# A change to a kernel

A Trainium2 kernel in Tile for eight cores. Each change is traced through the code before it is run; then its result is given, and at the end why.

## The inputs

From the reference program:

~~~python
kernel_name = 'mk_flamingo_gated_d1_seqx_r4_f8da83'
~~~

The reference program's inputs, by name, type and shape, before any split over the cores:

~~~text
x: bfloat16 [64, 128, 256]
ctx_1024: bfloat16 [64, 128, 256]
g_xattn: bfloat16 [1]
g_ffn: bfloat16 [1]
L0_ffn_w_router: bfloat16 [256, 16]
L0_ffn_b_router: bfloat16 [16]
L0_ffn_w1: bfloat16 [1024, 256]
L0_ffn_b1: bfloat16 [1024]
L0_ffn_w2: bfloat16 [256, 1024]
L0_ffn_b2: bfloat16 [256]
~~~

## The kernel

This version passes the check below.

~~~python
import numpy as np
from concourse import bass, mybir
from concourse.libnrt import get_dma_mask_from_physical, logical_to_physical_core_id, PhysicalAddress
BF = mybir.dt.bfloat16
F32 = mybir.dt.float32
ALU = mybir.AluOpType
AF = mybir.ActivationFunctionType
ENG = mybir.EngineType
NB, S, D, H, NH, NE = 8, 128, 256, 1024, 16, 16
NC = 8
BIG = -1.0e30
def input_shard_spec():
    sh = (("core_a", "core_b", "hbm"), None, None)
    return {"x": sh, "ctx_1024": sh}
def _consts(nc):
    import ml_dtypes
    ident = np.eye(128, dtype=np.float32)
    p = np.arange(128)
    par = np.stack([(p // 16) % 2 == 0, (p // 16) % 2 == 1], axis=1).astype(np.float32)
    ind = np.zeros((16, H), np.float32)
    for e in range(NE):
        ind[e, 64 * e:64 * (e + 1)] = 1.0
    return (
        nc.inline_tensor(ident.astype(ml_dtypes.bfloat16), "ident_c"),
        nc.inline_tensor(par, "par_c"),
        nc.inline_tensor(ind.astype(ml_dtypes.bfloat16), "ind_c"),
    )
def kernel(tc, ins, outs):
    nc = tc.nc
    out = outs[0]
    x_d, c_d = ins["x"], ins["ctx_1024"]
    ident_d, par_d, ind_d = _consts(nc)
    with (
        tc.sbuf_pool(name="const", bufs=1) as cp,
        tc.sbuf_pool(name="work", bufs=3) as wp,
        tc.sbuf_pool(name="pt", bufs=3) as ptp,
        tc.psum_pool(name="ps", bufs=2) as sp,
        tc.psum_pool(name="pm", bufs=1) as mp,
    ):
        ident = cp.tile([128, 128], BF, name="ident")
        par = cp.tile([128, 2], F32, name="par")
        ind = cp.tile([128, H], BF, name="ind")
        mks = [cp.tile([128, 128], BF, name=f"mk{i}") for i in range(3)]
        xt = [cp.tile([128, 2, D], BF, name=f"x{i}") for i in range(4)]
        vt = [cp.tile([128, 2, D + 16], BF, name=f"v{i}") for i in range(4)]
        w1n = cp.tile([128, 8, D], BF, name="w1n")
        w2n = cp.tile([128, 2, H], BF, name="w2n")
        wr = cp.tile([128, 2, NE], BF, name="wr")
        br = cp.tile([128, NE], BF, name="br")
        b2 = cp.tile([128, D], BF, name="b2")
        g = cp.tile([128, 2], BF, name="g")
        xv = x_d[:, :, :].rearrange("b s d -> s b d")
        cv = c_d[:, :, :].rearrange("b s d -> s b d")
        w1v = ins["L0_ffn_w1"][:, :].rearrange("(c p) d -> p c d", p=128)
        nc.scalar.dma_start(out=w1n[:, 0:4, :], in_=w1v[:, 0:4, :])
        nc.scalar.preload_act_table_set("natural_log_exp_and_others")
        nc.sync.dma_start(out=xt[0][:, 0, :], in_=xv[:, 0, :])
        nc.sync.dma_start(out=ident[:], in_=ident_d[:, :])
        nc.sync.dma_start(out=vt[0][:, 0, 0:D], in_=cv[:, 0, :])
        nc.sync.dma_start(out=xt[0][:, 1, :], in_=xv[:, 1, :])
        nc.sync.dma_start(out=par[:], in_=par_d[:, :])
        nc.sync.dma_start(out=w1n[:, 4:8, :], in_=w1v[:, 4:8, :])
        nc.sync.dma_start(out=vt[0][:, 1, 0:D], in_=cv[:, 1, :])
        nc.sync.dma_start(out=xt[1][:], in_=xv[:, 2:4, :])
        nc.sync.dma_start(out=w2n[:], in_=ins["L0_ffn_w2"][:, :].rearrange("(c p) h -> p c h", p=128))
        nc.gpsimd.memset(ind[:], 0.0)
        for i in range(4):
            nc.gpsimd.memset(vt[i][:, :, D:D + 16], 1.0)
        nc.gpsimd.dma_start(out=g[:, 0:1], in_=ins["g_xattn"][:].unsqueeze(0).to_broadcast([128, 1]))
        nc.gpsimd.dma_start(out=g[:, 1:2], in_=ins["g_ffn"][:].unsqueeze(0).to_broadcast([128, 1]))
        nc.gpsimd.dma_start(out=wr[:], in_=ins["L0_ffn_w_router"][:, :].rearrange("(c p) e -> p c e", p=128))
        nc.gpsimd.dma_start(out=b2[:], in_=ins["L0_ffn_b2"][:].unsqueeze(0).to_broadcast([128, D]))
        nc.sync.dma_start(out=vt[1][:, :, 0:D], in_=cv[:, 2:4, :])
        nc.sync.dma_start(out=xt[2][:], in_=xv[:, 4:6, :])
        nc.sync.dma_start(out=ind[1:17, :], in_=ind_d[:, :])
        nc.sync.dma_start(out=ind[0:1, :], in_=ins["L0_ffn_b1"][:].unsqueeze(0))
        nc.sync.dma_start(out=br[:], in_=ins["L0_ffn_b_router"][:].unsqueeze(0).to_broadcast([128, NE]))
        nc.sync.dma_start(out=vt[2][:, :, 0:D], in_=cv[:, 4:6, :])
        nc.sync.dma_start(out=xt[3][:], in_=xv[:, 6:8, :])
        nc.sync.dma_start(out=vt[3][:, :, 0:D], in_=cv[:, 6:8, :])
        tg = cp.tile([128, 2], F32, name="tg")
        eps = cp.tile([128, 1], F32, name="eps")
        ones = cp.tile([128, 128], BF, name="ones")
        wrf = cp.tile([128, 2, NE], F32, name="wrf")
        wrh = cp.tile([128, 2, 2, NE], BF, name="wrh")
        w1T = cp.tile([128, 2, H], BF, name="w1T")
        w2T = cp.tile([128, 8, D], BF, name="w2T")
        recv = cp.tile([128, NC, NB, D], BF, name="recv")
        yo = [cp.tile([128, D], BF, name=f"yo{b}") for b in range(NB)]
        mv1 = [cp.tile([128, 2, 2], F32, name=f"mv1_{i}") for i in range(4)]
        nm1 = [cp.tile([128, 2], F32, name=f"nm1_{i}") for i in range(4)]
        rs1 = [cp.tile([128, 2], F32, name=f"rs1_{i}") for i in range(4)]
        xh = [cp.tile([128, D], BF, name=f"xh{b}") for b in range(NB)]
        bank = {"o": "a", "tx": "a", "lp": "a", "mT": "c", "hp0": "b", "tq": "b", "hp1": "c", "y": "d"}
        def mtile(name, tag=None):
            return mp.tile([128, 512], F32, name=name, tag=tag or bank[name])
        def mtile_bf(name, tag=None):
            return mp.tile([128, 1024], BF, name=name, tag=tag or bank[name])
        def X(b):
            return xt[b // 2][:, b % 2, :]
        def V(b):
            return vt[b // 2][:, b % 2, :]
        st = {}
        def ln1_stats_v(i, js=(0, 1)):
            for j in js:
                s6 = wp.tile([128, 6], F32, name="s6")
                nc.vector.bn_stats(s6[:], xt[i][:, j, :])
                nc.vector.bn_aggr(mv1[i][:, j, :], s6[:])
            w = slice(js[0], js[-1] + 1)
            nc.vector.tensor_scalar(nm1[i][:, w], mv1[i][:, w, 0], -1.0, None, ALU.mult)
        def ln1_stats_a(i, js=(0, 1)):
            w = slice(js[0], js[-1] + 1)
            nc.scalar.activation(rs1[i][:, w], mv1[i][:, w, 1], AF.Ln, bias=eps[:])
            nc.scalar.activation(rs1[i][:, w], rs1[i][:, w], AF.Exp, scale=-0.5)
        def ln1_stats(i, js=(0, 1)):
            ln1_stats_v(i, js)
            ln1_stats_a(i, js)
        def mvn(v):
            if ("mvn", v) not in st:
                st["mvn", v] = wp.tile([128, 2, 2], F32, name="mvn")
            return st["mvn", v]
        def ln1_next(b):
            s6 = wp.tile([128, 6], F32, name="s6")
            nc.vector.bn_stats(s6[:], X(b))
            yield
            mv = mvn(b - 4)
            nc.vector.bn_aggr(mv[:, 1, :], s6[:])
            yield
            nm = wp.tile([128, 1], F32, name="nmn")
            nc.vector.tensor_scalar(nm[:], mv[:, 1, 0:1], -1.0, None, ALU.mult)
            st["nm", b] = nm
            yield
        def ln1_apply(b, eng):
            i, j = b // 2, b % 2
            if b >= 4:
                eng.tensor_scalar(xh[b][:], X(b), st.pop(("nm", b))[:], st.pop(("rs", b))[:], ALU.add, ALU.mult)
                return
            eng.tensor_scalar(xh[b][:], X(b), nm1[i][:, j:j + 1], rs1[i][:, j:j + 1], ALU.add, ALU.mult)
        def T_pe(b):
            p = mtile_bf("tq")
            for c in range(2):
                nc.tensor.transpose(p[:, 128 * c:128 * c + 128], xh[b][:, 128 * c:128 * c + 128], ident[:])
            for c in range(2):
                nc.tensor.transpose(p[:, 256 + 128 * c:384 + 128 * c], V(b)[:, 128 * c:128 * c + 128], ident[:])
            st["tq", b] = p
        def T_ev(b):
            p = st.pop(("tq", b))
            kT = wp.tile([128, 2, 128], BF, name="kT")
            qT = wp.tile([128, 2, 2, 128], BF, name="qT")
            pq = p[:, 0:256].rearrange("p (c q) -> p c q", c=2)
            nc.vector.tensor_scalar(qT[:, :, 0, :], pq, par[:, 0:1], None, ALU.mult)
            yield
            nc.vector.tensor_scalar(qT[:, :, 1, :], pq, par[:, 1:2], None, ALU.mult)
            yield
            nc.vector.tensor_copy(kT[:], p[:, 256:512].rearrange("p (c q) -> p c q", c=2))
            st["qk", b] = (qT, kT)
            yield
        def S_pe(b):
            qT, kT = st.pop(("qk", b))
            ss = [sp.tile([128, 8, 128], F32, name="s") for _ in range(2)]
            for c in range(2):
                for t in range(2):
                    for g2 in range(2):
                        r = 32 * (2 * t + g2)
                        nc.tensor.matmul(
                            ss[t][:, 4 * g2 + 2 * c:4 * g2 + 2 * c + 2, :],
                            lhsT=kT[r:r + 32, c, :], rhs=qT[r:r + 32, c, :, :],
                            start=True, stop=True, tile_position=(r, 0))
            for t in range(2):
                st["s", b, t] = ss[t]
        def S_exp(b, t):
            P = ptp.tile([128, 8, 128], BF, name=f"P{t}")
            nc.scalar.activation(P[:], st.pop(("s", b, t))[:], AF.Exp, scale=0.25)
            st["P", b, t] = P
        def S_mask(b, t):
            P = st["P", b, t]
            nc.gpsimd.affine_select(out=P[:], in_=P[:], pattern=[[0, 8], [1, 128]], compare_op=ALU.is_ge,
                                    fill=0.0, base=0, channel_multiplier=-1)
        def PV_pe(b, t):
            if t == 0:
                st["o", b] = mtile("o")
            o = st["o", b]
            P = st.pop(("P", b, t))
            for i in range(8):
                g2, c, eo = (i >> 2) & 1, (i >> 1) & 1, i & 1
                h = 8 * c + 2 * (2 * t + g2) + eo
                rhs = V(b)[:, 16 * h:D + 16].rearrange("p (n d) -> p n d", d=16)[:, ::(16 - h), :]
                nc.tensor.matmul(o[:, 32 * h:32 * h + 32], lhsT=P[:, i, :], rhs=rhs, start=True, stop=True)
        def PV_ev(b):
            o = st.pop(("o", b))
            ov = o[:].rearrange("p (h n d) -> p h n d", h=16, n=2)
            a = wp.tile([128, D], BF, name="a")
            rd = wp.tile([128, 16, 1], F32, name="rd")
            nc.vector.reciprocal(rd[:], ov[:, :, 1, 0:1])
            yield
            nc.vector.scalar_tensor_tensor(a[:].rearrange("p (h d) -> p h d", h=16), ov[:, :, 0, :], tg[:, 0:1],
                                           rd[:].to_broadcast([128, 16, 16]), ALU.mult, ALU.mult)
            yield
            x1 = wp.tile([128, D], BF, name="x1")
            nc.vector.tensor_tensor(x1[:], a[:], X(b), ALU.add)
            st["x1", b] = [x1]
            yield
            s6 = wp.tile([128, 6], F32, name="s6f")
            mv = mvn(b)
            nc.vector.bn_stats(s6[:], x1[:])
            yield
            nc.vector.bn_aggr(mv[:, 0, :], s6[:])
            st["x1", b] += [mv]
            yield
            x1b = wp.tile([128, D], BF, name="x1b")
            nc.vector.tensor_tensor(x1b[:], x1[:], b2[:], ALU.add)
            st["x1b", b] = x1b
            yield
        def PV_rs(b):
            mv = st["x1", b][1]
            n = 2 if b + 4 < NB else 1
            lnv = wp.tile([128, 2], F32, name="lnv")
            rr = wp.tile([128, 2], F32, name="rr")
            r2g = wp.tile([128, 1], F32, name="r2g")
            mk = mks[b % 3]
            nc.scalar.activation(lnv[:, 0:n], mv[:, 0:n, 1], AF.Ln, bias=eps[:])
            nc.scalar.activation(rr[:, 0:n], lnv[:, 0:n], AF.Exp, scale=-0.5)
            r2 = rr[:, 0:1]
            if n == 2:
                st["rs", b + 4] = rr[:, 1:2]
            st["x1", b] += [r2, mk, r2g]
            yield
            nc.scalar.activation(mk[:, 0:1], lnv[:, 0:1], AF.Exp, scale=0.5)
            nc.scalar.activation(mk[:, 32:33], mv[:, 0, 0:1], AF.Copy)
            nc.scalar.activation(r2g[:], rr[:, 0:1], AF.Copy, scale=tg[:, 1:2])
            yield
        def X_pe(b):
            x1 = st["x1", b][0]
            p = mtile_bf("tx")
            for c in range(2):
                nc.tensor.transpose(p[:, 128 * c:128 * c + 128], x1[:, 128 * c:128 * c + 128], ident[:])
            st["tx", b] = p
        def X_ev(b):
            xT = wp.tile([128, 2, 128], BF, name="xT")
            nc.vector.tensor_copy(xT[:], st.pop(("tx", b))[:, 0:256].rearrange("p (c q) -> p c q", c=2))
            st["xT", b] = xT
        def R_pe(b):
            xT = st["xT", b]
            lp = mtile("lp")
            for c in range(2):
                for l in range(2):
                    nc.tensor.matmul(lp[:, 0:16], lhsT=xT[:, c, :], rhs=wrh[:, l, c, :], start=(c + l == 0),
                                     stop=(c + l == 2))
            st["lp", b] = lp
        def R_ev(b):
            _, _, r2, mk, _ = st["x1", b]
            lg = wp.tile([128, 16], F32, name="lg")
            nc.vector.scalar_tensor_tensor(lg[:], st.pop(("lp", b))[:, 0:16], r2, br[:], ALU.mult, ALU.add)
            yield
            m8 = wp.tile([128, 8], F32, name="m8")
            nc.vector.max(m8[:], lg[:])
            yield
            nc.vector.tensor_scalar(mk[:, 1:17], lg[:], m8[:, 3:4], BIG, ALU.is_lt, ALU.mult)
            yield
        def M_pe(b):
            p = mtile_bf("mT")
            nc.tensor.transpose(p[:, 0:128], st["x1", b][3][:], ident[:])
            st["mT", b] = p
        def M_ev(b):
            mT = wp.tile([128, 128], BF, name="mTs")
            nc.vector.tensor_copy(mT[:], st.pop(("mT", b))[:, 0:128])
            st["mTs", b] = mT
        def F1_pe(b, half, jjs=(0, 1, 2, 3)):
            xT, mT = st["xT", b], st["mTs", b]
            if jjs[0] == 0:
                st["hp", b, half] = mtile(f"hp{half}")
            hp = st["hp", b, half]
            for jj in jjs:
                j = 4 * half + jj
                for c in range(2):
                    nc.tensor.matmul(hp[:, 128 * jj:128 * jj + 128], lhsT=w1T[:, c, 128 * j:128 * j + 128],
                                     rhs=xT[:, c, :], start=(c == 0), stop=False)
                nc.tensor.matmul(hp[:, 128 * jj:128 * jj + 128], lhsT=ind[:, 128 * j:128 * j + 128], rhs=mT[:],
                                 start=False, stop=True)
        def F1_ev(b, half):
            hT = wp.tile([128, 4, 128], BF, name=f"hT{half}")
            nc.scalar.activation(hT[:], st.pop(("hp", b, half))[:].rearrange("p (j q) -> p j q", j=4), AF.Relu)
            st["hT", b, half] = hT
        def F2_pe(b, half):
            if half == 0:
                st["y", b] = mtile("y")
            hT = st.pop(("hT", b, half))
            for jj in range(4):
                j = 4 * half + jj
                nc.tensor.matmul(st["y", b][:, 0:256], lhsT=hT[:, jj, :], rhs=w2T[:, j, :], start=(j == 0), stop=(j == 7))
        def F2_ev(b):
            _, _, _, _, r2g = st.pop(("x1", b))
            nc.vector.scalar_tensor_tensor(yo[b][:], st.pop(("y", b))[:, 0:256], r2g[:], st.pop(("x1b", b))[:], ALU.mult, ALU.add)
        def W1(k):
            p = mtile_bf("tw", "cd"[k])
            for c in range(2):
                for j in range(4):
                    nc.tensor.transpose(p[:, 512 * c + 128 * j:512 * c + 128 * j + 128],
                                        w1n[:, 4 * k + j, 128 * c:128 * c + 128], ident[:])
            yield
            nc.vector.tensor_copy(w1T[:, :, 512 * k:512 * k + 512], p[:].rearrange("p (c h) -> p c h", c=2))
            yield
        def W2(j2):
            p = mtile_bf("tw", "c")
            for jj in range(4):
                j = 4 * j2 + jj
                for c in range(2):
                    nc.tensor.transpose(p[:, 256 * jj + 128 * c:256 * jj + 128 * c + 128],
                                        w2n[:, c, 128 * j:128 * j + 128], ident[:])
            yield
            dst, src = w2T[:, 4 * j2:4 * j2 + 4, :], p[:].rearrange("p (j d) -> p j d", j=4)
            nc.scalar.copy(dst, src)
            yield
        def WS(k):
            p = mtile("ws", "d")
            for c in range(2):
                nc.tensor.matmul(p[:], lhsT=ones[:], rhs=w1T[:, c, 512 * k:512 * k + 512], start=(c == 0),
                                 stop=(c == 1))
            yield
            nc.scalar.activation(ind[32:33, 512 * k:512 * k + 512], p[32:33, :], AF.Copy, scale=-256.0)
            yield
        def WR():
            p = mtile("wc", "d")
            for c in range(2):
                nc.tensor.matmul(p[:, 0:16], lhsT=ones[:], rhs=wr[:, c, :], start=(c == 0), stop=(c == 1))
            yield
            for c in range(2):
                nc.vector.tensor_tensor(wrf[:, c, :], wr[:, c, :], p[:, 0:16], ALU.subtract)
            nc.vector.tensor_copy(wrh[:, 0, :, :], wrf[:])
            nc.vector.tensor_tensor(wrh[:, 1, :, :], wrf[:], wrh[:, 0, :, :], ALU.subtract)
            yield
        def gates():
            nc.vector.tensor_scalar(tg[:], tg[:], 1.0, None, ALU.add)
            nc.vector.reciprocal(tg[:], tg[:])
            nc.vector.tensor_scalar(tg[:], tg[:], -2.0, 1.0, ALU.mult, ALU.add)
        ovw = out[:, :, :].rearrange("(r b) s d -> s r b d", r=NC)
        phys = [logical_to_physical_core_id(n) for n in range(128)]
        def send(b):
            for arm in tc.SwitchCoreId([ENG.Pool, ENG.SP], n=128):
                r = arm.logical % 8
                root = phys[arm.logical - r]
                if r:
                    pa = PhysicalAddress.from_phys(root)
                    cc.remote_dma(recv[:, r, b, :], yo[b][:], remote_sem=cc.sems[b], pid=pa.pnc,
                                  routing_id=pa.rid, dma_engine_mask=get_dma_mask_from_physical(int(arm), root))
                else:
                    if b == 0:
                        cc.wait_entry_barrier(synchronizes=[])
                    nc.sync.dma_start(out=ovw[:, 0, b, :], in_=yo[b][:])
                    inc = sum(bin(get_dma_mask_from_physical(phys[arm.logical + q], root)).count("1")
                              for q in range(1, 8))
                    cc.wait_inc(cc.sems[b], inc, acquire=[recv[:, 1:8, b, :]])
                    nc.sync.dma_start(out=ovw[:, 1:8, b, :], in_=recv[:, 1:8, b, :])
        with tc.collective(replica_groups=[list(range(8))], shared_outs=[recv[:]], sems=NB) as cc:
            with tc.manual_schedule(engines={ENG.PE, ENG.Activation, ENG.DVE, ENG.Pool}):
                nc.vector.memset(eps[:], 1e-5)
                for m in mks:
                    nc.gpsimd.memset(m[:], 0.0)
                nc.vector.memset(ones[:], 1.0 / 256)
                def go(g, n=9):
                    for _ in range(n):
                        if next(g, 1):
                            break
                w10, w11, w20, w21, ws0, ws1, wc = W1(0), W1(1), W2(0), W2(1), WS(0), WS(1), WR()
                w10, w11, w20, w21, ws0, ws1, wc = W1(0), W1(1), W2(0), W2(1), WS(0), WS(1), WR()
                ln1_stats(0, (0,))
                ln1_apply(0, nc.vector)
                ln1_stats(0, (1,))
                T_pe(0)
                go(w10, 1)
                go(T_ev(0))
                ln1_apply(1, nc.vector)
                go(w10, 1)
                S_pe(0)
                S_exp(0, 0)
                S_mask(0, 0)
                nc.scalar.activation(tg[:], g[:], AF.Exp, scale=2.0)
                S_exp(0, 1)
                S_mask(0, 1)
                T_pe(1)
                go(w11, 1)
                go(T_ev(1))
                gates()
                go(w11, 1)
                S_pe(1)
                S_exp(1, 0)
                ln1_stats(1)
                ln1_apply(2, nc.gpsimd)
                S_mask(1, 0)
                S_exp(1, 1)
                ln1_apply(3, nc.gpsimd)
                S_mask(1, 1)
                go(ws0)
                PV_pe(0, 0)
                PV_pe(0, 1)
                go(wc, 1)
                go(w20)
                T_pe(2)
                pv = PV_ev(0)
                te = T_ev(2)
                ln = ln1_next(4)
                go(pv, 1)
                go(ln, 1)
                go(pv, 1)
                go(ln, 1)
                go(pv, 1)
                go(ln, 1)
                go(wc, 1)
                X_pe(0)
                go(pv, 1)
                X_ev(0)
                go(pv, 1)
                go(te)
                go(ws1)
                go(w21)
                S_pe(2)
                rs = PV_rs(0)
                go(rs, 1)
                R_pe(0)
                re = R_ev(0)
                S_exp(2, 0)
                S_mask(2, 0)
                go(re, 1)
                T_pe(3)
                te = T_ev(3)
                go(rs, 1)
                S_exp(2, 1)
                go(te, 1)
                go(re, 1)
                go(te, 1)
                go(re, 1)
                go(te, 1)
                M_pe(0)
                M_ev(0)
                nc.vector.tensor_scalar(b2[:], b2[:], tg[:, 1:2], None, ALU.mult)
                go(pv)
                go(ln1_next(5))
                for v in range(1, NB + 1):
                    hv, hs, ht = v < NB, v + 2 < NB, v + 3 < NB
                    pv = te = re = rs = iter(())
                    if hv:
                        PV_pe(v, 0)
                        PV_pe(v, 1)
                        pv = PV_ev(v)
                    go(pv, 3)
                    F1_pe(v - 1, 0)
                    F1_ev(v - 1, 0)
                    if v + 3 < NB:
                        ln1_apply(v + 3, nc.gpsimd)
                    if v + 1 < NB:
                        S_mask(v + 1, 1)
                    if v >= 3:
                        send(v - 3)
                    if hs:
                        S_pe(v + 2)
                    F1_pe(v - 1, 1, (0, 1))
                    if not hs:
                        F1_pe(v - 1, 1, (2, 3))
                    if hv:
                        X_pe(v)
                        go(pv, 2)
                        if v == 1:
                            go(ln1_next(6))
                            go(ln1_next(7))
                        X_ev(v)
                        rs = PV_rs(v)
                        go(rs, 1)
                    if hs:
                        F1_pe(v - 1, 1, (2, 3))
                    else:
                        F2_pe(v - 1, 0)
                    F1_ev(v - 1, 1)
                    go(rs, 1)
                    if hs:
                        S_exp(v + 2, 0)
                        S_mask(v + 2, 0)
                        S_exp(v + 2, 1)
                    if ht:
                        T_pe(v + 3)
                        te = T_ev(v + 3)
                    if hv:
                        R_pe(v)
                        re = R_ev(v)
                    go(te, 1)
                    go(re, 1)
                    go(te, 1)
                    go(re, 1)
                    go(te, 1)
                    go(re, 1)
                    go(pv)
                    if hs:
                        F2_pe(v - 1, 0)
                    F2_pe(v - 1, 1)
                    if hv:
                        M_pe(v)
                        M_ev(v)
                    F2_ev(v - 1)
                send(NB - 2)
                send(NB - 1)
~~~

## The check

Each version is built for the chip and then run in the instruction-level simulator with its race detector on. The run must end, and the outputs must be finite and agree with the reference within bounds. A version can fail by a data race, a semaphore race, a deadlock, NaN or inf, wrong values, a read of memory that it has not written, or a refusal by the build. The simulator fills memory that was never written with NaN and refuses most reads of bytes that still belong to an earlier tile. Tile gives a tile its slot at its first write; tiles of one tag take their slots in the order in which the code first writes them, while other ready work may be reordered; a deadlock over slots is found when the kernel is built. The race detector takes semaphore waits and drains, with what follows from them, as order. Queue order serves between TensorE's matmuls and transposes, except in the row-tile case below; on another engine it does not order a compute instruction's write after an earlier compute instruction's read, whatever the distance. It also counts as data races, when nothing orders them, two engines on one PSUM bank and 32-partition quadrant, reads included; two matmuls from different row tiles of one tiling mode into one bank and quadrant; and two Pool instructions in which different Q7 cores both read or both write the same 16 partitions, the cores being counted from each operand's start partition. A wait on an engine's compute instruction covers its earlier compute instructions. Most reads of SBUF or PSUM bytes last written under another tensor's name are refused, padding included.

## Change 1, to the kernel above

~~~diff
--- before.py
+++ after.py
@@ -309,7 +309,10 @@
                                         w2n[:, c, 128 * j:128 * j + 128], ident[:])
             yield
             dst, src = w2T[:, 4 * j2:4 * j2 + 4, :], p[:].rearrange("p (j d) -> p j d", j=4)
-            nc.scalar.copy(dst, src)
+            if j2 == 0:
+                nc.scalar.copy(dst, src)
+            else:
+                nc.vector.tensor_copy(dst, src)
             yield
         def WS(k):
             p = mtile("ws", "d")
@@ -320,7 +323,7 @@
             nc.scalar.activation(ind[32:33, 512 * k:512 * k + 512], p[32:33, :], AF.Copy, scale=-256.0)
             yield
         def WR():
-            p = mtile("wc", "d")
+            p = mtile("wc", "b")
             for c in range(2):
                 nc.tensor.matmul(p[:, 0:16], lhsT=ones[:], rhs=wr[:, c, :], start=(c == 0), stop=(c == 1))
             yield
@@ -384,16 +387,17 @@
                 go(w11, 1)
                 S_pe(1)
                 S_exp(1, 0)
+                go(wc, 1)
                 ln1_stats(1)
                 ln1_apply(2, nc.gpsimd)
                 S_mask(1, 0)
                 S_exp(1, 1)
                 ln1_apply(3, nc.gpsimd)
                 S_mask(1, 1)
+                go(wc, 1)
                 go(ws0)
                 PV_pe(0, 0)
                 PV_pe(0, 1)
-                go(wc, 1)
                 go(w20)
                 T_pe(2)
                 pv = PV_ev(0)
@@ -405,36 +409,40 @@
                 go(ln, 1)
                 go(pv, 1)
                 go(ln, 1)
-                go(wc, 1)
                 X_pe(0)
+                go(te, 1)
+                go(pv, 1)
+                go(te, 1)
                 go(pv, 1)
                 X_ev(0)
-                go(pv, 1)
-                go(te)
-                go(ws1)
-                go(w21)
-                S_pe(2)
+                go(te, 1)
                 rs = PV_rs(0)
                 go(rs, 1)
+                S_pe(2)
                 R_pe(0)
                 re = R_ev(0)
                 S_exp(2, 0)
                 S_mask(2, 0)
-                go(re, 1)
+                go(ln1_next(5))
                 T_pe(3)
                 te = T_ev(3)
-                go(rs, 1)
-                S_exp(2, 1)
+                go(re, 1)
                 go(te, 1)
                 go(re, 1)
                 go(te, 1)
                 go(re, 1)
                 go(te, 1)
+                go(rs, 1)
+                go(ws1, 1)
+                go(w21, 1)
+                go(ws1, 1)
+                S_exp(2, 1)
+                nc.vector.tensor_scalar(b2[:], b2[:], tg[:, 1:2], None, ALU.mult)
+                go(w21, 1)
                 M_pe(0)
                 M_ev(0)
-                nc.vector.tensor_scalar(b2[:], b2[:], tg[:, 1:2], None, ALU.mult)
+                go(ln1_next(6))
                 go(pv)
-                go(ln1_next(5))
                 for v in range(1, NB + 1):
                     hv, hs, ht = v < NB, v + 2 < NB, v + 3 < NB
                     pv = te = re = rs = iter(())
@@ -460,7 +468,6 @@
                         X_pe(v)
                         go(pv, 2)
                         if v == 1:
-                            go(ln1_next(6))
                             go(ln1_next(7))
                         X_ev(v)
                         rs = PV_rs(v)
~~~

### Trace

1. Hunks in order.
 - W2: the evacuation of `W2(1)` into `w2T[:, 4:8, :]` moves from ScalarE to VectorE; `W2(0)` stays on ScalarE.
 - WR: the `wc` tile moves from PSUM tag "d" to tag "b", shared with `tq` and `hp0`.
 - First prologue hunk: WR's matmuls now follow `S_exp(1, 0)`, and its VectorE half follows `S_mask(1, 1)`; both old calls go.
 - Second prologue hunk: `T_ev(2)` is spread around `X_pe(0)`/`X_ev(0)`; `PV_rs(0)` precedes `S_pe(2)`; `ln1_next(5)` moves up; `ws1` and `w21` go after the router steps; the second `rs` step moves later; the `b2` scaling moves above `M_pe(0)`; `ln1_next(6)` leaves the loop.
 - Loop: at v == 1 only `ln1_next(7)` remains.

2. Method for deadlock. PE, Activation, DVE and Pool are under `manual_schedule`, so each follows the printed order. Data dependences then point back to earlier lines. A cycle can only come from a slot: a tile whose first write needs a release by an accessor that stands later. So each tag's order needs a check.

3. Tag "b", one slot. Is the previous tile fully read before each new one? Order now: tq(0), tq(1), wc, tq(2), tq(3), hp0(0). tq(1) is drained by `go(T_ev(1))`, before the first `go(wc, 1)`. wc is read by the two `tensor_tensor(wrf..., p[:, 0:16], ALU.subtract)` in the second `go(wc, 1)`, printed before `T_pe(2)`. The three `go(te, 1)` around `X_ev(0)` drain tq(2) before `T_pe(3)`. The next three drain tq(3) before `F1_pe(0, 0)`. Every release stands ahead of the next first write.

4. Tag "d": W1(1), ws0, ws1, y(0). W1(1) is copied out by the second `go(w11, 1)`; `go(ws0)` runs both halves; ws1's first half is the matmul, the second is the ScalarE copy to `ind[32:33, 512:1024]`, both before the loop. y(0) starts at `F2_pe(0, 0)` inside v = 1. With wc absent the chain is shorter and holds.

5. Tag "c": W1(0), w20, w21, mT(0), hp1(0). `go(w20)` runs whole, with its ScalarE copy. w21's transposes come later; its VectorE copy is the second `go(w21, 1)`, printed before `M_pe(0)`. `M_ev(0)` drains mT(0) before `F1_pe(0, 1, (0, 1))`. No later line is needed.

6. Tag "a": o(0), tx(0), lp(0), o(1). o(0) is read by PV_ev steps 1 and 2, both before `X_pe(0)`. `X_ev(0)` precedes `R_pe(0)`. lp(0) is read at the first `go(re, 1)`, after `T_pe(3)` but before `PV_pe(1, 0)`. Between them PE only runs T_pe(3), ws1, w21 and M_pe, none in "a". Closed by that `go(re, 1)`.

7. Tag "s", two slots of two banks. `S_pe(2)` needs both tiles of S(1); `S_exp(1, 0)` and `S_exp(1, 1)` are far earlier. `S_pe(3)` in v = 1 needs `S_exp(2, 0)` and `S_exp(2, 1)`; the latter is now after the second `go(ws1, 1)`, still before the loop. `S_mask(2, 1)` is in v = 1 through `S_mask(v + 1, 1)`, after that exp.

8. Generator counts. PV_ev(0) has six steps. Three run before `X_pe(0)` (x1 is made at step 3, so the transpose has its input), then bn_stats, then bn_aggr, which appends `mv`. `PV_rs(0)` then finds `st["x1", b][1]`. It reads `mv[:, 0:2, 1]`; plane 1 is written by step 2 of `ln1_next(4)`, whose three steps all ran. The sixth step, x1b, runs in the final `go(pv)`. T_ev(2) gets exactly three steps before `S_pe(2)` pops `("qk", 2)`. R_ev(0) and T_ev(3) each get three.

9. R_ev(0) unpacks five entries: `_, _, r2, mk, _`. The list reaches five at the first `go(rs, 1)`, by `st["x1", b] += [r2, mk, r2g]`. The body of `re` starts only at its first `go`, later. mk columns 1 to 16 are written by VectorE, columns 0 and 32 by the second `go(rs, 1)`; all precede `M_pe(0)`. The other columns hold the Pool memset.

10. Who writes `wrh` before `R_pe(0)`? The second half of WR, now earlier. Its inputs are `ones` (memset at the head) and `wr` (a DMA issued before the block, depending on no PE work). `wrh` residual and main parts are in the same order as before. The tensor_tensor has one PSUM and one SBUF input, and the Trainium skill's PSUM page allows VectorE at most one tensor input from PSUM, so it is legal.

11. `nmn` has three slots. Could moving `ln1_next(6)` forward exhaust them? Before the loop nm(4), nm(5), nm(6) fill all three. nm(7) is the fourth, in v = 1 after `go(pv, 2)`. It needs nm(4) released by `ln1_apply(4, nc.gpsimd)`, the `if v + 3 < NB` line, printed earlier in v = 1. That Pool instruction needs rr(0), written by the first `rs` step, and Pool has only `S_mask(2, 0)` in front, which needs `S_exp(2, 0)`. Neither waits on the VectorE nm(7). Had nm(7) also moved out, this would be a cycle; it did not.

12. `mvn` also has three slots: mvn(0), mvn(1) by `ln1_next(5)`, mvn(2) by `ln1_next(6)`, mvn(3) by `ln1_next(7)`. The last needs mvn(0) free; its last reader is `mk[:, 32:33]` in the second `rs` step, before the loop. In v = 1 PV_ev(1) reuses mvn(1) from `st`, and PV_rs(1) reads both planes, each written. At v = 4, mvn(4) needs mvn(1), read out by PV_rs(1). The `s6` tiles are read by VectorE's next step only.

13. Other work tags: rr(0) is read by `ln1_apply(4)`, and rr(3) comes in v = 3. kT/qT(3) take the slots of (0), consumed by `S_pe(0)`. P0 and P1 of 2 are third users. lg, m8, xT, x1 keep their order. None depends on a later line.

14. b2: `tensor_scalar(b2..., tg[:, 1:2], ...)` still precedes the final `go(pv)` which adds b2 in x1b(0), and follows `gates()`. It is scaled once. Values unchanged.

15. Completeness of `ind` and `w2T`: `F1_pe(0, 0)` reads ind after both ws copies. `F2_pe(0, 1)` reads `w2T[:, 4:8, :]`, written by VectorE from a fully written bf16 PSUM tile; VectorE reads PSUM at any dtype and writes SBUF here, legal. ScalarE's half and VectorE's half are disjoint.

16. PSUM conflicts: wc occupies its own live slot, with cross-engine handovers through Tile's releases and dependences. wc and its neighbours in "b" use the full array, no row tile is involved. Its `start=(c == 0)` opens one group alone in the bank, so the bit clearing harms nobody, and only the written columns 0 to 15 are read. S_pe's row tiles keep one bank per `g2`.

17. Weighing: no missing writer, no miscounted generator, no slot released only by a later line. The riskiest new access is the early nm(6) claiming the third `nmn` slot; it closes by `ln1_apply(v + 3, nc.gpsimd)` standing before `ln1_next(7)`. Next is wc in bank "b", closed by the second `go(wc, 1)` before `T_pe(2)`. The forecast is a pass with unchanged values.

Verdict before the run: it passes the check (chance of passing: 93 in 100).

### Result

The version passed the check.

## Why change 1 passed

A near version deadlocked:

~~~text
concourse.bass_interp.DeadlockException: Deadlock detected!
Tile mT_435 (needed by I-436, InstMatmult from kernel.py::262) is waiting for a slot of tag 'c' of pool 'pm' (bufs=1); all of that tag's slots are held by tw_422.
If the tiles on a line above must be live at the same time, raise bufs= for their tag or give some of them another tag.
Core 0, ins I-438, InstTensorCopy from kernel.py::266 deadlocked waiting for instruction I-436, InstMatmult from kernel.py::262 to complete in instruction I-438
Core 0, ins I-439, InstTensorCopy from kernel.py::315 deadlocked waiting for instruction I-438, InstTensorCopy from kernel.py::266 to start in instruction I-439
[cut]
~~~

From that version to this one:

~~~diff
--- before.py
+++ after.py
@@ -439,7 +439,7 @@
                 S_exp(2, 1)
                 nc.vector.tensor_scalar(b2[:], b2[:], tg[:, 1:2], None, ALU.mult)
+                go(w21, 1)
                 M_pe(0)
                 M_ev(0)
-                go(w21, 1)
                 go(ln1_next(6))
                 go(pv)
~~~

The most fragile place is tag "c" of pool `pm`, which has `bufs=1`. The tile of `W2(1)`, named `tw` and given tag "c", must be emptied before `mtile_bf("mT")`, also in bank "c", can be first written by `M_pe(0)`. The change moves that emptying from ScalarE to VectorE, the engine that also runs `M_ev(0)`. What keeps it right is the second `go(w21, 1)`, which holds `nc.vector.tensor_copy(dst, src)` and stands before `M_pe(0)`.

The near version had that line after `M_ev(0)`. Its message gives the ring. Tile `mT_435`, needed by I-436, waits for the slot held by `tw_422`. I-438, the `M_ev(0)` copy on VectorE, waits for I-436. I-439, a copy from the W2 line, waits for I-438 to start, because VectorE follows printed order under `manual_schedule`. I-439 is the read that would release `tw_422`. Moving one line up breaks the ring.

The rule comes from the code and the message: a one-slot tag must be drained by an instruction that its engine reaches before any instruction needing the next tile. The build found the near version's cycle, so it gave no program. The passing kernel before the change ran `go(w21)` whole, with a ScalarE copy, well before `M_pe(0)`.

On a chip. No chip run of this version is shown, and a pass in the simulator leaves that open.

The trace in hindsight. The forecast was right. Step 5 decided it: the `w21` copy is "printed before `M_pe(0)`", the order the near version broke.

Step 11 is false in "Had nm(7) also moved out, this would be a cycle". Its release is `ln1_apply(4, nc.gpsimd)` on Pool, which needs nm(4), rr(0) and, ahead in the queue, `S_mask(2, 0)`. None needs VectorE work after nm(7), so the printed dependences give no ring (not run).

Step 17 is false in "closes by `ln1_apply(v + 3, nc.gpsimd)`": nm(6) is the third user of three slots and needs no release. The riskiest access was the VectorE copy of `w21`.

The pass settles the slot doubts of steps 3 to 7, 12 and 13 in the build. No step rested on a left-out line.

To carry over. When an evacuation of a one-slot PSUM tag moves to another engine, check that its copy stands, on that engine, before every instruction that waits for the tag's next tile. A release printed later makes a ring only if its engine must also wait for the blocked one.
